# A change to a kernel

A Trainium2 kernel in Tile. Each change is traced through the code before it is run; then its result is given, and at the end why.

## The inputs

From the reference program:

~~~python
kernel_name = 'mk_conv_preact_d2_conv_nchw256_27b024'
~~~

The reference program's inputs, by name, type and shape:

~~~text
x: float32 [8, 256, 64, 64]
L0_conv_w1: float32 [32, 256]
L0_conv_b1: float32 [32]
L0_conv_w2: float32 [32, 256]
L0_conv_b2: float32 [32]
L0_conv_w3: float32 [256, 256]
L0_conv_b3: float32 [256]
L0_conv_bn1_g: float32 [320]
L0_conv_bn1_b: float32 [320]
L0_conv_bn1_m: float32 [320]
L0_conv_bn1_v: float32 [320]
L0_conv_cw1: float32 [32, 320]
L0_conv_bn2_g: float32 [32]
L0_conv_bn2_b: float32 [32]
L0_conv_bn2_m: float32 [32]
L0_conv_bn2_v: float32 [32]
L0_conv_cw2: float32 [288, 32]
L0_conv_cb2: float32 [288]
L1_conv_Wq: float32 [256, 256]
L1_conv_bq: float32 [256]
L1_conv_Wk: float32 [256, 256]
L1_conv_bk: float32 [256]
L1_conv_Wv: float32 [256, 256]
L1_conv_bv: float32 [256]
L1_conv_Wp: float32 [64, 2]
L1_conv_bp: float32 [64]
L1_conv_Wfc: float32 [2304, 256]
L1_conv_w1: float32 [256, 1, 3, 3]
L1_conv_w2: float32 [256, 1, 3, 3]
L1_conv_rate1: float32 []
L1_conv_rate2: float32 []
~~~

## The kernel

This version passes the check below.

~~~python
from contextlib import ExitStack
import numpy as np
import concourse.bass as bass
import concourse.tile as tile
from concourse import mybir
from concourse.masks import make_identity
from concourse._compat import with_exitstack
F32 = mybir.dt.float32
BF16 = mybir.dt.bfloat16
AF = mybir.ActivationFunctionType
ALU = mybir.AluOpType
AX = mybir.AxisListType
PSUM = bass.MemoryType.PSUM
DRAM = bass.MemoryType.DRAM
P = 128
C = 256
NCT = C // P
H = W = 64
HW = H * W
R = 8
BAND = R * W
NB = H // R
GN_EPS = 1e-5
BN_EPS = 1e-5
REL = 32
KK = 9
NQR = P // REL
SR = R // NQR
SHARE = C // REL
PIECE = SR * W
RUN = (SR - 1) * (W + 2) + W
HALF = P // 2
HP = W + 2
HR = R + 2
HEADS = 4
HD = C // HEADS
KA = 7
PAD = KA // 2
WP = W + 2 * PAD
TQ = 8
NT = W // TQ
NQ = TQ * TQ
RP = R + 2 * PAD
KW = TQ + 2 * PAD
NKEY = KW * KW
CHUNK = R * KW
NPROB = 2 * CHUNK
NEG = -1.0e30
TABLES = "natural_log_exp_and_others"
AHEAD = NB + 4
AHEAD0 = AHEAD + NB + 1
STEPS = NCT * NT // 2
TAPS = (((0, 1), (2,)), ((3,), (4,)), ((5,), (6,)), ((7,), (8,))), tuple(((k, k + 1, k + 2), ()) for k in (0, 3, 6))
TAPS_AT = (-1, 1, 3, 5), (0, 2, 4)
PRODUCTS_AT = ((1, 2, 4), (1, 2), (1, 2), (1, 2)), ((7, 14, 10), (9, 17, 13), (12, 20, 16))
CB3, CBQ, CBK, CBP, CWP0, CWP1, CW1, CW2, CBV = 0, 1, 2, 3, 4, 5, 6, 15, 24
NCHAN = 25
PG, PB, PM, PV, PB21, PG2, PB2, PM2, PV2, PCB2 = 0, 3, 6, 9, 12, 13, 14, 15, 16, 17
NPAR = 26
RLOC, RR1, RR2 = 0, WP, WP + 1
NROW = WP + 2
def taps(first, last, i, j):
    r0, r1 = max(first, 1 - i), min(last, H + 1 - i)
    return r0, r1, max(0, 1 - j), min(W, W + 1 - j)
@with_exitstack
def conv_layers_kernel(ctx: ExitStack, tc: tile.TileContext, ins: dict, out: bass.AP):
    nc = tc.nc
    x_in = ins["x"]
    B = x_in.shape[0]
    const = ctx.enter_context(tc.tile_pool(name="const", bufs=1))
    def x_tile(use, b, i):
        bufs = {"xs": 1, "xc": 2, "xr": 2}[use]
        return w0.tile([P, NCT, BAND], F32, tag=use, name=f"{use}_{b}_{i}", bufs=bufs)
    def load_x(b, i, use, t=None):
        t = x_tile(use, b, i) if t is None else t
        nc.sync.dma_start(
            out=t, in_=x_in[b].rearrange("(t p) n -> p t n", p=P)[:, :, i * BAND : (i + 1) * BAND]
        )
        return t
    late = []
    def load(name, shape, src=None, now=True):
        t = const.tile(shape, F32, name=f"c_{name}")
        late.append(lambda: nc.scalar.dma_start(out=t, in_=ins[name] if src is None else src))
        if now:
            late.pop()()
        return t
    nc.scalar.preload_act_table_set(TABLES)
    gmat = load("gmat", [P, P])
    par = load("par", [P, NPAR])
    chan = load("chan", [P, NCT, NCHAN], ins["chan"].rearrange("(t p) n -> p t n", p=P))
    rowp = load("rowp", [P, NROW], ins["rowp"].partition_broadcast(P))
    w12 = load("w12", [P, NCT, 2 * REL], ins["w12"].rearrange("(t p) n -> p t n", p=P))
    w3 = load("w3", [P, NCT, C], ins["w3"].rearrange("(t p) n -> p t n", p=P))
    c1 = load("c1", [P, 3, REL])
    gq = load("gq", [P, P])
    gc = load("gc", [P, NCT, P])
    c2 = load("c2", [P, KK, HALF], now=False)
    wq = load("wq", [P, NCT, C], ins["wq"].rearrange("(t p) n -> p t n", p=P), now=False)
    wk = load("wk", [P, NCT, C], ins["wk"].rearrange("(t p) n -> p t n", p=P), now=False)
    wv = load("wv", [P, NCT, C], ins["wv"].rearrange("(t p) n -> p t n", p=P), now=False)
    wfc_in = ins["wfc"].rearrange("(t p) k n -> p t k n", p=P)
    wfc = load("wfc", [P, NCT, KK - 1, C], wfc_in[:, :, : KK - 1], now=False)
    ident = const.tile([P, P], F32, name="ident")
    make_identity(nc, ident)
    mask = load("mask", [P, NKEY], now=False)
    probs = [const.tile([P, 2, NPROB], F32, name=f"prob_{i}") for i in range(3)]
    x3n = [const.tile([P, R, HP], F32, name=f"x3n_{ct}") for ct in range(NCT)]
    h2n = [const.tile([P, SR, HP], F32, name=f"h2n_{i}") for i in range(2)]
    h2s = const.tile([P, SR, HP], F32, name="h2s")
    for t in probs + x3n + h2n + [h2s]:
        nc.gpsimd.memset(t, 0.0)
    def inverse_root(v):
        nc.scalar.activation(v, v, AF.Ln)
        nc.scalar.activation(v, v, AF.Exp, scale=-0.5)
    def rstd_(out_, var, eps):
        nc.vector.tensor_scalar(out_, var, eps, None, ALU.add)
        inverse_root(out_)
    bn1s = const.tile([P, 3], F32, name="bn1s")
    bn1b = const.tile([P, 3], F32, name="bn1b")
    bn2s = const.tile([P, 1], F32, name="bn2s")
    bn2b = const.tile([P, 1], F32, name="bn2b")
    for s, t, g, b_, m, v, n, p in (
        (bn1s, bn1b, PG, PB, PM, PV, 3, P),
        (bn2s, bn2b, PG2, PB2, PM2, PV2, 1, P),
    ):
        rstd_(s, par[:p, v : v + n], BN_EPS)
        nc.vector.tensor_mul(s, s, par[:p, g : g + n])
        nc.vector.tensor_mul(t, s, par[:p, m : m + n])
        nc.vector.tensor_sub(t, par[:p, b_ : b_ + n], t)
    bq = const.tile([P, NCT], F32, name="bq")
    for ct in range(NCT):
        nc.vector.tensor_scalar(bq[:, ct : ct + 1], chan[:, ct, CBQ : CBQ + 1], HD**-0.5, None, ALU.mult)
    rate1, rate2 = rowp[:, RR1 : RR1 + 1], rowp[:, RR2 : RR2 + 1]
    bv = const.tile([P, NCT], F32, name="bv")
    for ct in range(NCT):
        nc.vector.tensor_mul(bv[:, ct : ct + 1], chan[:, ct, CBV : CBV + 1], rate1)
    loc = rowp[:, RLOC : RLOC + WP]
    pecol = const.tile([P, W], F32, name="pecol")
    perow = const.tile([P, WP], F32, name="perow")
    nc.vector.tensor_scalar(
        pecol, loc[:, PAD : PAD + W], chan[:, 0, CWP0 : CWP0 + 1], chan[:, 0, CBP : CBP + 1], ALU.mult, ALU.add
    )
    nc.vector.tensor_scalar(perow, loc, chan[:, 0, CWP1 : CWP1 + 1], None, ALU.mult)
    stat = ctx.enter_context(tc.tile_pool(name="stat", bufs=2))
    w0 = ctx.enter_context(tc.tile_pool(name="l0", bufs=2))
    w1 = ctx.enter_context(tc.tile_pool(name="l1", bufs=2))
    ps = ctx.enter_context(tc.tile_pool(name="ps", bufs=1, space=PSUM))
    dram = ctx.enter_context(tc.tile_pool(name="dram", bufs=3 * NB, space=DRAM))
    def layer1_loads():
        last = w1.tile([P, NCT, 1, C], F32, tag="oc", name="last", bufs=1)
        for f in late:
            f()
        nc.scalar.dma_start(out=last, in_=wfc_in[:, :, KK - 1 :])
        def first():
            nc.vector.tensor_scalar(wv, wv, rate1, None, ALU.mult)
        def difference(kt):
            nc.vector.tensor_sub(wfc[:, kt], wfc[:, kt], last[:, kt].to_broadcast([P, KK - 1, C]))
        return [first, lambda: difference(0), lambda: difference(1)]
    class Image:
        def __init__(self):
            self.x2, self.x3, self.x3q, self.xg, self.xc, self.x1 = {}, {}, {}, {}, {}, {}
            self.yp, self.vc, self.vd, self.vt, self.xr, self.pe = {}, {}, {}, {}, {}, {}
            self.qb, self.kb, self.hid, self.sums = {}, {}, {}, {}
    images = [Image() for b in range(B)]
    place, later = [0], []
    def after(n, f):
        later.append((place[0] + n, f))
    def advance():
        place[0] += 1
        ready = [f for p, f in later if p <= place[0]]
        later[:] = [d for d in later if d[0] > place[0]]
        for f in ready:
            f()
    def gn_affine(sts, means, name, done):
        n = len(sts)
        mv = stat.tile([P, n, 2], F32, name=f"mv_{name}", tag=f"mv{n}")
        for ct, st in enumerate(sts):
            nc.vector.bn_aggr(mv[:, ct, :], st)
        mean, var = mv[:, :, 0], mv[:, :, 1]
        gm, d, sc, bi = (stat.tile([P, n], F32, name=f"{v}_{name}", tag=f"{v}{n}") for v in ("gm", "d", "sc", "bi"))
        def group_means(v, k):
            pg = ps.tile([P, n], F32, name=f"pg_{name}_{k}", tag="gen", bufs=4)
            nc.tensor.matmul(pg, means, v, start=True, stop=True)
            return pg
        def a1():
            pg = group_means(mean, 0)
            after(2, lambda: a2(pg))
        def a2(pg):
            nc.vector.tensor_copy(gm, pg)
            for ct in range(n):
                c = slice(ct, ct + 1)
                nc.vector.tensor_scalar(d[:, c], pg[:, c], mean[:, c], None, ALU.subtract)
                nc.vector.tensor_scalar(d[:, c], d[:, c], d[:, c], var[:, c], ALU.mult, ALU.add)
            after(5, a3)
        def a3():
            pg = group_means(d, 1)
            after(2, lambda: a4(pg))
        def a4(pg):
            nc.vector.tensor_scalar(sc, pg, GN_EPS, None, ALU.add)
            after(2, a5)
        def a5():
            inverse_root(sc)
            after(4, a6)
        def a6():
            for ct in range(n):
                c = slice(ct, ct + 1)
                nc.vector.tensor_scalar(bi[:, c], gm[:, c], sc[:, c], -1.0, ALU.mult, ALU.mult)
            done(sc, bi)
        after(3, a1)
    def first_stats(b, i, use="xs", t=None, n=9):
        im = images[b]
        if i == 0:
            im.st0 = stat.tile([P, NCT, NB, 6], F32, tag="st", name=f"st0_{b}")
        x = load_x(b, i, use, t)
        def take():
            for ct in range(NCT):
                nc.vector.bn_stats(im.st0[:, ct, i, :], x[:, ct, :])
        after(n, take)
        return x
    def scaled_weights(b):
        im = images[b]
        def scale(sc, bi):
            im.w12s = w0.tile([P, NCT, 2 * REL], F32, tag="w12s", name=f"w12s_{b}", bufs=1)
            im.w3s = w0.tile([P, NCT, C], F32, tag="w3s", name=f"w3s_{b}", bufs=1)
            for kt in range(NCT):
                nc.scalar.activation(im.w12s[:, kt], w12[:, kt], AF.Copy, scale=sc[:, kt : kt + 1])
                nc.scalar.activation(im.w3s[:, kt], w3[:, kt], AF.Copy, scale=sc[:, kt : kt + 1])
            after(5, lambda: through(bi))
        def through(bi):
            pb = ps.tile([P, 1 + NCT], F32, tag="gen", name=f"pb_{b}", bufs=4)
            for m, to, w in ((0, 0, w12), (0, 64, w12), (1, 0, w3[:, :, :P]), (2, 0, w3[:, :, P:])):
                for kt in range(NCT):
                    nc.tensor.matmul(
                        pb[to : to + w.shape[2], m : m + 1], w[:, kt], bi[:, kt : kt + 1],
                        start=(kt == 0), stop=(kt == NCT - 1),
                    )
            after(2, lambda: biases(pb))
        def biases(pb):
            im.bias = w0.tile([P, 1 + NCT], F32, tag="bias", name=f"bias_{b}")
            nc.vector.tensor_add(im.bias[:, 0:1], pb[:, 0:1], par[:, PB21 : PB21 + 1])
            for ct in range(NCT):
                nc.vector.tensor_add(
                    im.bias[:, 1 + ct : 2 + ct], pb[:, 1 + ct : 2 + ct], chan[:, ct, CB3 : CB3 + 1]
                )
        gn_affine([im.st0[:, ct] for ct in range(NCT)], gmat, f"a{b}", scale)
    def small_maps(b, i, home):
        im = images[b]
        p12 = home[:, 2 * P :].rearrange("p (r c) -> p r c", r=R // 2)
        for kt in range(NCT):
            for u in range(2):
                nc.tensor.matmul(
                    p12[64 * u : 64 * u + 64], im.w12s[:, kt, :],
                    im.xc[i][:, kt, u * BAND // 2 : (u + 1) * BAND // 2],
                    start=(kt == 0), stop=(kt == NCT - 1),
                )
        im.x2[i] = w0.tile([P, HR, W], F32, tag="x2", name=f"x2_{b}_{i}", bufs=2)
        return lambda u: write_maps(b, i, p12, u)
    def write_maps(b, i, p12, half):
        im = images[b]
        t, bias = im.x2[i], im.bias
        for u in half:
            r, o = u * R // 2, 64 * u
            for q, (dst, src) in enumerate(((1, 0), (0, 0), (0, 1))):
                n = W - (q != 1)
                nc.scalar.activation(
                    t[32 * q : 32 * q + 32, r + 1 : r + 1 + R // 2, dst : dst + n],
                    p12[o : o + 32, :, src : src + n], AF.Identity, bias=bias[o : o + 32, 0:1],
                )
            nc.scalar.activation(
                t[96:128, r : r + R // 2, :], p12[o + 32 : o + 64], AF.Identity, bias=bias[o + 32 : o + 64, 0:1]
            )
        if half[-1] == 0:
            return
        nc.gpsimd.tensor_copy(t[0:32, 1 : 1 + R, 0:1], t[0:32, 1 : 1 + R, 2:3])
        nc.gpsimd.tensor_copy(t[64:96, 1 : 1 + R, W - 1 : W], t[64:96, 1 : 1 + R, W - 3 : W - 2])
        if i == 0:
            nc.gpsimd.tensor_copy(t[0:96, 0, :], t[0:96, 2, :])
        else:
            nc.gpsimd.tensor_copy(t[0:96, 0, :], im.x2[i - 1][0:96, R, :])
            nc.gpsimd.tensor_copy(im.x2[i - 1][0:96, R + 1, :], t[0:96, 1, :])
        if i == NB - 1:
            nc.gpsimd.tensor_copy(t[0:96, R + 1, :], t[0:96, R - 1, :])
    def value_maps(b, i, mt, alone):
        im = images[b]
        if mt == 0:
            im.x3[i] = dram.tile([C, R, HP], F32, tag="x3", name=f"x3_{b}_{i}")
        p3 = ps.tile([P, BAND], F32, tag="gen", name=f"p3_{b}_{i}_{mt}", bufs=4)
        for kt in range(NCT):
            nc.tensor.matmul(
                p3, im.w3s[:, kt, mt * P : (mt + 1) * P], im.xc[i][:, kt, :],
                start=(kt == 0), stop=(kt == NCT - 1),
            )
        p3 = p3.rearrange("p (r c) -> p r c", r=R)
        bias = im.bias[:, 1 + mt : 2 + mt]
        if b == 0 and i < 2:
            nc.vector.tensor_scalar(x3n[mt][:, :, 1 : 1 + W], p3, bias, None, ALU.add)
        else:
            nc.scalar.activation(x3n[mt][:, :, 1 : 1 + W], p3, AF.Identity, bias=bias)
        queue = nc.scalar if alone else nc.sync
        queue.dma_start(out=im.x3[i][mt * P : (mt + 1) * P], in_=x3n[mt])
    def values_by_group(b, i):
        im = images[b]
        t = im.x3q[i] = w0.tile([P, SHARE, SR + 2, HP], F32, tag="x3q", name=f"x3q_{b}_{i}", bufs=2)
        x3 = {j: im.x3[j].rearrange("(g s) r c -> g s r c", s=SHARE) for j in range(max(i - 1, 0), min(i + 2, NB))}
        for q in range(NQR):
            d = t[q * REL : (q + 1) * REL]
            lo, hi = max(q * SR - 1, 0), min(q * SR + SR + 1, R)
            nc.sync.dma_start(out=d[:, :, lo - q * SR + 1 : hi - q * SR + 1], in_=x3[i][:, :, lo:hi])
            if q == 0 and i == 0:
                nc.gpsimd.memset(d[:, :, 0], 0.0)
            elif q == 0:
                nc.sync.dma_start(out=d[:, :, 0], in_=x3[i - 1][:, :, R - 1])
            if q == NQR - 1 and i == NB - 1:
                nc.gpsimd.memset(d[:, :, SR + 1], 0.0)
            elif q == NQR - 1:
                nc.sync.dma_start(out=d[:, :, SR + 1], in_=x3[i + 1][:, :, 0])
    def x_by_group(b, i, alone):
        tag, pool = ("ex", w1) if alone else ("xg", w0)
        t = pool.tile([P, SHARE, SR, W], F32, tag=tag, name=f"xg_{b}_{i}", bufs=3 if alone else 2)
        images[b].xg[i] = t
        nc.sync.dma_start(out=t.rearrange("p s r c -> p (s r c)"), in_=ins["xg"][b, i])
    def hidden_maps(b, i, alone, gap):
        im = images[b]
        hids = []
        h2 = h2n[i % 2][:, :, :W]
        def hidden(t):
            n = P if t == 0 else 96
            tag, bufs = ("hid", 2) if alone or t < 2 else ("xs", 1)
            hid = w0.tile([P, R, W], F32, tag=tag, name=f"hid_{b}_{i}_{t}", bufs=bufs)
            nc.scalar.activation(
                hid[:n], im.x2[i][:n, t : t + R, :], AF.Relu, bias=bn1b[:n, t : t + 1], scale=bn1s[:n, t : t + 1]
            )
            hids.append(hid)
        def conv(home, first, last, start, stop):
            ph = home[:, 2 * P : 3 * P].rearrange("p (r c) -> p r c", r=SR)
            for t in range(first, last):
                n = P if t == 0 else 96
                for q in range(NQR):
                    nc.tensor.matmul(
                        ph[q * REL : (q + 1) * REL], c1[:n, t], hids[t][:n, q * SR : (q + 1) * SR],
                        start=(t == start), stop=(t == stop),
                    )
            return ph
        def relu(v):
            for a, z in ((0, HALF), (HALF, 0)):
                o, z = slice(a, a + HALF), slice(z, z + HALF)
                nc.scalar.activation(h2s[o, :, :W], v[z], AF.Relu, bias=bn2b[z], scale=bn2s[z])
            nc.scalar.activation(h2, v, AF.Relu, bias=bn2b, scale=bn2s)
        def inner(home):
            ph = conv(home, 0, 3, 0, 2)
            after(1, lambda: relu(ph))
        hidden(0)
        after(3 if alone else 5, lambda: hidden(1))
        if alone:
            home = ps.tile([P, 4 * P], F32, tag="acc", name=f"ph_{b}_{i}")
            after(7, lambda: conv(home, 0, 2, 0, 2))
            after(8, lambda: hidden(2))
            after(12, lambda: after(gap, lambda ph=conv(home, 2, 3, 0, 2): relu(ph)))
        else:
            after(18, lambda: hidden(2))
        return [inner]
    def tap_weights(b, i, u, alone, at):
        im = images[b]
        lots = TAPS[alone][u]
        ks = [k for lot in lots for k in lot]
        n = len(ks)
        pws = [
            ps.tile([P, len(lot), SR * HP], F32, tag="gen", name=f"pw_{b}_{i}_{u}_{r}", bufs=4)
            for r, lot in enumerate(lots) if lot
        ]
        side = [slice(0, HALF), slice(HALF, P)]
        for m in range(len(lots[0])):
            for q in range(2):
                for r, lot in enumerate(lots):
                    if m < len(lot):
                        h2 = (h2n[i % 2] if q == r else h2s)[side[r]].rearrange("p r c -> p (r c)")
                        nc.tensor.matmul(pws[r][side[q], m], c2[side[r], lot[m]], h2, start=True, stop=True)
        weights = [pw[:, m] for pw, lot in zip(pws, lots) for m in range(len(lot))]
        def product(j):
            k = ks[j]
            if alone and j == n - 1:
                prod = w1.tile([P, NCT, RP, W], F32, tag="yp", name=f"prod_{b}_{i}_{k}", bufs=3)
                prod = prod.rearrange("p t r c -> p (t r c)")[:, : SHARE * SR * HP]
                prod = prod.rearrange("p (s n) -> p s n", s=SHARE)
            else:
                prod = w0.tile([P, SHARE, SR * HP], F32, tag="prod", name=f"prod_{b}_{i}_{k}", bufs=3)
            at = k // 3 * HP + k % 3
            nc.vector.scalar_tensor_tensor(
                prod[:, :, :RUN], weights[j][:, :RUN].unsqueeze(1).to_broadcast([P, SHARE, RUN]),
                par[:, PCB2 + k : PCB2 + k + 1],
                im.x3q[i].rearrange("p s r c -> p s (r c)")[:, :, at : at + RUN], ALU.add, ALU.mult,
            )
            if alone and j == n - 1:
                after(9, lambda: gather(prod))
            else:
                nc.gpsimd.tensor_add(im.xg[i], im.xg[i], rows(prod))
            if k == KK - 2 + (not alone):
                if alone:
                    after(15, combine)
                after(16 if alone else 7, take)
        def rows(v):
            return v.rearrange("p s (r c) -> p s r c", c=HP)[..., :W]
        def gather(prod):
            if u == 0:
                im.part = score_tile(f"sum_{b}_{i}").rearrange("p t (s r c) -> p t s r c", r=SR, c=W)
            for t in range(2):
                nc.tensor.matmul(
                    im.part[:, t], ident, rows(prod)[:, t * SHARE // 2 : (t + 1) * SHARE // 2],
                    start=(u == 0), stop=(u == KK // n - 1),
                )
        def combine():
            x = im.xg[i].rearrange("p s r c -> p (s r c)")
            nc.vector.tensor_add(x, im.part.rearrange("p t s r c -> p (t s r c)"), x)
        def take():
            x = im.xg[i]
            if i == 0:
                im.st1 = stat.tile([P, 2 * NB, 6], F32, tag="st1", name=f"st1_{b}")
            for t in range(2):
                v = x[:, t * SHARE // 2 : (t + 1) * SHARE // 2].rearrange("p s r c -> p (s r c)")
                nc.vector.bn_stats(im.st1[:, 2 * i + t, :], v)
            im.x1[i] = dram.tile([NQR, NCT, P, PIECE], F32, tag="x1", name=f"x1_{b}_{i}")
            if alone:
                after(9, lambda: keep(nc.scalar))
            else:
                keep(nc.sync)
        def keep(queue):
            queue.dma_start(
                out=im.x1[i].rearrange("q t (g s) n -> (q t g) (s n)", s=SHARE),
                in_=im.xg[i].rearrange("p s r c -> p (s r c)"),
            )
        for j in range(n):
            after(at[j], lambda j=j: product(j))
    def norm_rows(b):
        im = images[b]
        def keep(sc, bi):
            both = stat.tile([P, 2], F32, name=f"both_{b}", tag="both")
            nc.vector.tensor_copy(both[:, 0:1], sc)
            nc.vector.tensor_copy(both[:, 1:2], bi)
            after(3, lambda: by_channel(both))
        def by_channel(both):
            pg = ps.tile([P, NCT, 2], F32, tag="gen", name=f"pgc_{b}", bufs=4)
            for ct in range(NCT):
                nc.tensor.matmul(pg[:, ct], gc[:, ct], both, start=True, stop=True)
            after(2, lambda: take(pg))
        def take(pg):
            im.aff = stat.tile([P, NCT, 2], F32, name=f"aff_{b}", tag="aff")
            nc.vector.tensor_copy(im.aff, pg)
        gn_affine([im.st1], gq, f"b{b}", keep)
    def load_x1(b, i, ct, to, queue):
        queue.dma_start(
            out=to.rearrange("p (q n) -> p q n", q=NQR),
            in_=images[b].x1[i].rearrange("q t p n -> t p q n")[ct],
        )
    def load_rows(b, i, queue):
        im = images[b]
        yp = im.yp[i] = w1.tile([P, NCT, RP, W], F32, tag="yp", name=f"yp_{b}_{i}", bufs=3)
        def rows(at, j, q, first, last):
            v = yp[:, :, at : at + (last - first) // W].rearrange("p t r c -> p t (r c)")
            queue.dma_start(out=v, in_=im.x1[j][q].rearrange("t p n -> p t n")[:, :, first:last])
        for ct in range(NCT):
            load_x1(b, i, ct, yp[:, ct, PAD : PAD + R].rearrange("p r c -> p (r c)"), queue)
        if i:
            rows(0, i - 1, NQR - 2, PIECE - W, PIECE)
            rows(1, i - 1, NQR - 1, 0, PIECE)
        if i < NB - 1:
            rows(PAD + R, i + 1, 0, 0, PIECE)
            rows(PAD + R + SR, i + 1, 1, 0, W)
    def normalise(b, i, ct):
        im = images[b]
        v = im.yp[i][:, ct, PAD if i == 0 else 0 : PAD + R if i == NB - 1 else RP]
        nc.scalar.activation(v, v, AF.Identity, bias=im.aff[:, ct, 1:2], scale=im.aff[:, ct, 0:1])
    def strided(v, at, *dims):
        return bass.AP(v.tensor, v.offset + at, [v.ap[0], *dims])
    def value_rows(j):
        first, last = (PAD, R + 1) if j == 0 else (0, R) if j < NB else (R - 1, R + PAD)
        return first, last, first if j < NB else 0
    def values(b, j, half):
        im = images[b]
        if half == 0:
            tag, bufs = ("ex", 3) if (b, j) == (0, 1) else ("vc", 1)
            im.vc[j] = w1.tile([P, R // 2, C], F32, tag=tag, name=f"vc_{b}_{j}", bufs=bufs)
        vc, yp = im.vc[j], im.yp[min(j, NB - 1)]
        first, last, _ = value_rows(j)
        pv = ps.tile([P, 2, C], F32, tag="gen", name=f"pv_{b}_{j}_{half}", bufs=4)
        for g in range(2):
            r = first + 4 * half + 2 * g
            if r >= last:
                break
            for kt in range(NCT):
                nc.tensor.matmul(
                    pv[:, g], yp[:, kt, r : r + 2].rearrange("p r c -> p (r c)"), wv[:, kt],
                    start=(kt == 0), stop=(kt == NCT - 1),
                )
            n = g + 1
        def take():
            nc.scalar.copy(vc[:, 2 * half : 2 * half + n], pv[:, :n])
        return take
    def store_values(b, j):
        im = images[b]
        vc = im.vc[j]
        vd = im.vd[j] = dram.tile([R + 1, WP, C], F32, tag="v", name=f"vd_{b}_{j}")
        first, last, at = value_rows(j)
        count = (last - first) // 2
        for p in range(2):
            to = vd[at + p : at + p + 2 * count - 1 : 2, PAD : PAD + W]
            nc.sync.dma_start(out=to.rearrange("u c n -> c u n"), in_=vc[p * W : (p + 1) * W, :count])
        for d in range(1, PAD + 1):
            for to, c in ((PAD - d, d), (PAD + W - 1 + d, W - 1 - d)):
                o = vd[at : at + 2 * count, to].rearrange("(u p) n -> p u n", p=2)
                nc.sync.dma_start(out=o, in_=vc[c : c + W + 1 : W, :count])
    def mirror_rows(b, j):
        vd = images[b].vd[j]
        for d in range(1, PAD + 1):
            to, at = (PAD - d, PAD + d) if j == 0 else (PAD + d, PAD - d)
            nc.sync.dma_start(out=vd[to], in_=vd[at])
    def value_tile(b, j, u):
        im = images[b]
        vd = im.vd[j]
        vt = im.vt[j, u] = w1.tile([CHUNK, 2, C], F32, tag="vt", name=f"vt_{b}_{j}_{u}", bufs=11)
        at, n = (0, R) if j < NB else (1, 2 * PAD)
        for g in range(2):
            c0 = (2 * u + g) * TQ
            nc.sync.dma_start(out=vt[: n * KW, g], in_=vd[at : at + n, c0 : c0 + KW])
    def new_keys(i):
        return 2 * PAD if i else PAD, PAD + R if i == NB - 1 else KW
    def position(b, i):
        first, last = new_keys(i)
        n, a = last - first, i * R + first
        pe = images[b].pe[i] = w1.tile([P, KW - PAD, W], F32, tag="pe", name=f"pe_{b}_{i}", bufs=1)
        if b:
            nc.sync.dma_start(out=pe[:, :n], in_=kept[i])
            return
        nc.gpsimd.tensor_add(
            pe[:, :n],
            pecol.unsqueeze(1).to_broadcast([P, n, W]),
            perow[:, a : a + n].unsqueeze(2).to_broadcast([P, n, W]),
        )
        kept[i] = dram.tile([P, n, W], F32, tag=f"pe{i}", name=f"pe_{i}", bufs=1)
        after(9, lambda: nc.sync.dma_start(out=kept[i], in_=pe[:, :n]))
    kept = {}
    def key_block(b, i, ct):
        im = images[b]
        if (i, ct) not in im.kb:
            kb = im.kb[i, ct] = w1.tile([P, KW, WP], F32, tag="kb", name=f"kb_{b}_{i}_{ct}", bufs=3)
            if i:
                nc.gpsimd.tensor_copy(kb[:, : 2 * PAD], im.kb[i - 1, ct][:, R:])
    def queries(b, i, ct):
        im = images[b]
        nm = f"{b}_{i}_{ct}"
        key_block(b, i, ct)
        qb = im.qb[i, ct] = w1.tile([P, NT, TQ, TQ], F32, tag="qb", name=f"qb_{nm}")
        pq = ps.tile([P, R, W], F32, tag="gen", name=f"pq_{nm}", bufs=4)
        for kt in range(NCT):
            nc.tensor.matmul(
                pq, wq[:, kt, ct * P : (ct + 1) * P], im.yp[i][:, kt, PAD : PAD + R],
                start=(kt == 0), stop=(kt == NCT - 1),
            )
        nc.scalar.activation(
            qb.rearrange("p t r c -> p r t c"), pq.rearrange("p r (t c) -> p r t c", c=TQ),
            AF.Identity, bias=bq[:, ct : ct + 1], scale=HD**-0.5,
        )
    def keys(b, i, ct):
        im = images[b]
        first, last = new_keys(i)
        key_block(b, i, ct)
        kb, pe = im.kb[i, ct], im.pe[i]
        bk = chan[:, ct, CBK : CBK + 1]
        pieces = []
        for a in range(first, last, R):
            n = min(R, last - a)
            pk = ps.tile([P, R, W], F32, tag="gen", name=f"pk_{b}_{i}_{ct}_{a}", bufs=4)
            for kt in range(NCT):
                nc.tensor.matmul(
                    pk[:, :n], wk[:, kt, ct * P : (ct + 1) * P], im.yp[i][:, kt, a : a + n],
                    start=(kt == 0), stop=(kt == NCT - 1),
                )
            pieces.append((a, n, pk))
        def finish():
            for a, n, pk in pieces:
                nc.vector.scalar_tensor_tensor(
                    kb[:, a : a + n, PAD : PAD + W], pk[:, :n], bk, pe[:, a - first : a - first + n],
                    ALU.add, ALU.add,
                )
                for d in range(1, PAD + 1):
                    src = (W, n), (W - 1 - 2 * d, 2)
                    nc.vector.scalar_tensor_tensor(
                        strided(kb, a * WP + PAD - d, (WP, n), (W - 1 + 2 * d, 2)), strided(pk, d, *src), bk,
                        strided(pe, (a - first) * W + d, *src), ALU.add, ALU.add,
                    )
            if i in (0, NB - 1):
                after(2, reflect)
        def reflect():
            for d in range(1, PAD + 1):
                to, at = (PAD - d, PAD + d) if i == 0 else (last - 1 + d, last - 1 - d)
                nc.scalar.copy(kb[:, to], kb[:, at])
        return finish
    half = [slice(0, HD), slice(HD, P)]
    turn = [0]
    def score_tile(nm):
        return ps.tile([P, 2, 512], F32, tag="sco", name=f"sco_{nm}")
    def scores(b, i, ct, m, sco):
        im = images[b]
        qb, kb = im.qb[i, ct], im.kb[i, ct]
        for t in range(2):
            for h in range(2):
                c0 = (2 * m + t) * TQ
                nc.tensor.matmul(
                    score_of(sco, h, m)[half[t]], qb[half[h], 2 * m + t].rearrange("p r c -> p (r c)"),
                    kb[half[h], :, c0 : c0 + KW], start=True, stop=True,
                )
    def score_of(sco, h, m):
        return sco[:, h, m % 2 * NKEY : (m % 2 + 1) * NKEY]
    def masked(nm, m, sco):
        prob = probs[turn[0] % len(probs)]
        turn[0] += 1
        nmax = w1.tile([P, 2], F32, tag="nmax", name=f"nmax_{nm}", bufs=4)
        for h in range(2):
            nc.vector.tensor_tensor_reduce(
                prob[:, h, :NKEY], score_of(sco, h, m), mask, -1.0, 3.0e38, ALU.add, ALU.min, nmax[:, h : h + 1]
            )
        return prob, nmax
    def exponentials(nm, prob, nmax):
        tot = w1.tile([P, 2], F32, tag="tot", name=f"tot_{nm}", bufs=4)
        for h in range(2):
            nc.scalar.activation(
                prob[:, h, :NKEY], prob[:, h, :NKEY], AF.Exp, bias=nmax[:, h : h + 1], scale=-1.0,
                accum_out=tot[:, h : h + 1],
            )
        return tot
    def probabilities(prob, tot):
        nc.vector.reciprocal(tot, tot)
        for h in range(2):
            nc.scalar.activation(prob[:, h, :NKEY], prob[:, h, :NKEY], AF.Copy, scale=tot[:, h : h + 1])
    def transposed(nm, prob):
        ptp = ps.tile([CHUNK, 2, 2, P], F32, tag="gen", name=f"ptp_{nm}", bufs=4)
        for h in range(2):
            for ch in range(2):
                nc.tensor.transpose(ptp[:, h, ch], prob[:, h, ch * CHUNK : (ch + 1) * CHUNK], ident)
        pt = w1.tile([CHUNK, 2, 2, P], F32, tag="pt", name=f"pt_{nm}")
        nc.scalar.copy(pt, ptp)
        return pt
    def weighted_values(b, i, ct, m, pt, po):
        im = images[b]
        po = po[:, m % 2]
        for t in range(2):
            for ch in range(2):
                n = min(R, WP - (i + ch) * R) * KW
                for h in range(2):
                    nc.tensor.matmul(
                        po[half[h], :, t * TQ : (t + 1) * TQ],
                        im.vt[i + ch, m][:n, t, (2 * ct + h) * HD : (2 * ct + h + 1) * HD],
                        pt[:n, h, ch, t * NQ : (t + 1) * NQ],
                        start=(ch == 0), stop=(ch == 1),
                    )
        return po
    def small_tile(nm):
        return ps.tile([P, 4 * P], F32, tag="small", name=f"small_{nm}")
    def weigh_steps(steps, home):
        po = home[:, : 2 * P].rearrange("p (s r c) -> p s r c", s=2, r=R)
        return [(a, weighted_values(*a, pt, po)) for a, pt in steps]
    def add_values(b, i, ct, m, po):
        x = images[b].xr[i][:, ct].rearrange("p (r c) -> p r c", r=R)[:, :, 2 * m * TQ : 2 * (m + 1) * TQ]
        nc.vector.scalar_tensor_tensor(x, po, bv[:, ct : ct + 1], x, ALU.add, ALU.add)
    def depthwise_begin(b, i, ct):
        im = images[b]
        r0 = i * R
        nm = f"{b}_{i}_{ct}"
        yp = im.yp[i]
        lo, hi = (r0 + 1 if i else 0), min(r0 + R + 1, H)
        hid = im.hid[i, ct] = w1.tile([P, R + 2, W], F32, tag="hid1", name=f"hid1_{nm}", bufs=3)
        if i:
            nc.scalar.copy(hid[:, 0:2], im.hid[i - 1, ct][:, R : R + 2])
        for ra0, rb0 in ((lo, lo + 1), (lo + 1, hi)) if i == 0 else ((lo, hi),):
            acc = ps.tile([P, R, W], F32, tag="acc", name=f"acc1_{nm}_{ra0}")
            nc.scalar.activation(
                acc[:, : rb0 - ra0], yp[:, ct, PAD + ra0 - r0 : PAD + rb0 - r0], AF.Copy,
                scale=chan[:, ct, CW1 + 4 : CW1 + 5],
            )
            def tap(k, acc=acc, ra0=ra0, rb0=rb0):
                ra, rb, ca, cb = taps(ra0, rb0, k // 3, k % 3)
                o = acc[:, ra - ra0 : rb - ra0, ca:cb]
                dr, dc = k // 3 - 1 + PAD - r0, k % 3 - 1
                nc.vector.scalar_tensor_tensor(
                    o, yp[:, ct, ra + dr : rb + dr, ca + dc : cb + dc],
                    chan[:, ct, CW1 + k : CW1 + k + 1], o, ALU.mult, ALU.add,
                )
            def relu(acc=acc, ra0=ra0, rb0=rb0):
                nc.scalar.activation(hid[:, ra0 - r0 + 1 : rb0 - r0 + 1, :], acc[:, : rb0 - ra0], AF.Relu)
            ks = [k for k in range(KK) if k != 4 and taps(ra0, rb0, k // 3, k % 3)[0] < taps(ra0, rb0, k // 3, k % 3)[1]]
            if rb0 < hi:
                for k in ks:
                    tap(k)
                relu()
        return [lambda k=k: tap(k) for k in ks], relu
    def depthwise_middle(b, i, ct):
        r0 = i * R
        hid = images[b].hid[i, ct]
        acc = ps.tile([P, R, W], F32, tag="acc", name=f"acc2_{b}_{i}_{ct}")
        nc.scalar.activation(acc, hid[:, 1 : R + 1, :], AF.Copy, scale=chan[:, ct, CW2 + 4 : CW2 + 5])
        def tap(k):
            ra, rb, ca, cb = taps(r0, r0 + R, k // 3, k % 3)
            o = acc[:, ra - r0 : rb - r0, ca:cb]
            dr, dc = k // 3 - r0, k % 3 - 1
            nc.vector.scalar_tensor_tensor(
                o, hid[:, ra + dr : rb + dr, ca + dc : cb + dc],
                chan[:, ct, CW2 + k : CW2 + k + 1], o, ALU.mult, ALU.add,
            )
        return [lambda k=k: tap(k) for k in range(KK) if k != 4], acc
    def depthwise_end(b, i, ct, acc):
        oc = w1.tile([P, BAND], F32, tag="oc", name=f"oc_{b}_{i}_{ct}", bufs=1)
        nc.scalar.activation(oc, acc.rearrange("p r c -> p (r c)"), AF.Copy, scale=rate2)
        return oc
    def branch_weights(b, i, ct, m, j, ex):
        pf = ps.tile([P, R, W], F32, tag="gen", name=f"pf_{b}_{i}_{ct}_{m}_{j}", bufs=4)
        for kt in range(NCT):
            nc.tensor.matmul(
                pf, wfc[:, kt, 2 * m + j, ct * P : (ct + 1) * P],
                images[b].yp[i][:, kt, PAD : PAD + R],
                start=(kt == 0), stop=(kt == NCT - 1),
            )
        nc.scalar.activation(ex[:, j].rearrange("p (r c) -> p r c", r=R), pf, AF.Exp)
    def dynamic_sum(b, i, ct, ex, oc):
        tot = w1.tile([P, BAND], F32, tag="tots", name=f"tot_{b}_{i}_{ct}", bufs=1)
        xr = images[b].xr[i]
        engine = nc.vector if (b, i, ct) == (B - 1, NB - 1, NCT - 1) else nc.gpsimd
        engine.tensor_add(tot, ex[:, 1], ex[:, 0])
        def limit():
            engine.tensor_scalar(tot, tot, 1.0, 1.0e37, ALU.add, ALU.min)
        late = 2 if (i, ct) == (NB - 1, 0) else 0
        if late:
            after(5, limit)
        else:
            limit()
        rec = w1.tile([P, BAND // 2], F32, tag="rec", name=f"rec_{b}_{i}_{ct}", bufs=1)
        def quotient(u):
            v = tot[:, u * BAND // 2 : (u + 1) * BAND // 2]
            nc.vector.reciprocal(rec, v)
            after(1, lambda: engine.tensor_mul(v, v, rec))
        def weigh():
            engine.tensor_mul(oc, oc, tot)
            engine.tensor_add(xr[:, ct], xr[:, ct], oc)
            if ct == NCT - 1:
                after(6, store)
        def store():
            nc.sync.dma_start(
                out=out[b].rearrange("(t p) n -> p t n", p=P)[:, :, i * BAND : (i + 1) * BAND], in_=xr
            )
        after(9 + late, lambda: quotient(0))
        after(13 + late // 2, lambda: quotient(1))
        after(15 + late // 2, weigh)
    def beside(g, s):
        b, i = divmod(g, NB)
        bn, inx = divmod(g + 1, NB)
        head, mid, end = [], [], []
        early = i in (0, NB - 1)
        if g >= 0:
            if s == 2:
                mid.append(lambda: keys(b, i, 1) if early else queries(b, i, 1))
            if s == 3 and early:
                head.append(lambda: queries(b, i, 1))
            if s == 3 and not early:
                head.append(lambda: keys(b, i, 1))
        edge = inx in (0, NB - 1)
        if 0 <= g + 1 < B * NB:
            if s == 5 - edge:
                mid.append(lambda: position(bn, inx))
            if s == 6:
                mid.append(lambda: keys(bn, inx, 0) if edge else queries(bn, inx, 0))
            if s == 7:
                head.append(lambda: queries(bn, inx, 0) if edge else keys(bn, inx, 0))
        made = [(b, i + 2, (4, 5))] if g >= 0 and i < NB - 1 else []
        if i == NB - 1 and 0 <= b + 1 < B:
            made = [(b + 1, 0, (3, 4)), (b + 1, 1, (5, 7 if g >= 0 else 6))]
        for bb, j, d in made:
            if s in d and (j < NB or s == d[0]):
                mid.append(lambda bb=bb, j=j, d=d: values(bb, j, d.index(s)))
            if s == d[1]:
                end.append(lambda bb=bb, j=j: store_values(bb, j))
            if s == d[1] + 1 and j in (0, NB):
                end.append(lambda bb=bb, j=j: mirror_rows(bb, j))
            if s == 7 and j != 1:
                for u in range(NT // 2):
                    end.append(lambda bb=bb, j=j, u=u: value_tile(bb, j, u))
        if g >= 0 and i == 0 and s in (0, 2):
            for u in (s, s + 1):
                mid.append(lambda u=u: value_tile(b, 1, u))
        nxt = [(b, i + 2, 0)] if g > 0 and i + 2 < NB else [(0, 2, 5)] if g == -1 else []
        if i == NB - 1 and 0 <= b + 1 < B:
            nxt += [(b + 1, 0, 0), (b + 1, 1, 2)]
        for bb, ii, d in nxt:
            if s == d:
                queue = nc.sync if d < 5 else nc.scalar
                end.append(lambda bb=bb, ii=ii, queue=queue: load_rows(bb, ii, queue))
            if s in (d + 1, d + 2):
                end.append(lambda bb=bb, ii=ii, d=d: normalise(bb, ii, s - d - 1))
        alone = g < 0
        if 0 <= g + AHEAD < B * NB:
            bq_, iq = divmod(g + AHEAD, NB)
            if alone and s == 0:
                mid.append(lambda: small_maps(bq_, iq, small_tile(f"{bq_}_{iq}"))((0, 1)))
            if s == (2 if alone else 0):
                (mid if alone else end).append(lambda: value_maps(bq_, iq, 0, alone))
            if s == (3 if alone else 1):
                mid.append(lambda: value_maps(bq_, iq, 1, alone))
        if 0 <= g + AHEAD - 1 < B * NB and s == (2 if alone else 1):
            bh, ih = divmod(g + AHEAD - 1, NB)
            def hidden():
                parts = hidden_maps(bh, ih, alone, 4 if g < -1 else 8)
                if not alone:
                    convs.extend(parts)
            end.append(hidden)
        for gt, st in ((g, s), (g + 1, s - STEPS)):
            front = gt < -1
            if 0 <= gt + AHEAD - 2 < B * NB and st in TAPS_AT[front]:
                u = TAPS_AT[front].index(st)
                end.append(
                    lambda gt=gt, u=u, front=front: tap_weights(
                        *divmod(gt + AHEAD - 2, NB), u, front, PRODUCTS_AT[front][u]
                    )
                )
        return head, mid, end
    def steer(g, s):
        b, i = divmod(g, NB)
        if s == (2 if g >= 0 else 3) and i == NB - 2 and 0 <= b + 1 < B:
            norm_rows(b + 1)
        n = g + AHEAD + 1
        if s == 2 and n % NB == 0 and 0 < n < B * NB:
            scaled_weights(n // NB)
        if s == (3 if g < -1 else 2) and g + AHEAD0 < B * NB:
            first_stats(*divmod(g + AHEAD0, NB), n=15 if g >= -1 else 40 if g > -AHEAD else 60)
        if s == 5 and 0 <= g + 1 < B * NB:
            bn, inx = divmod(g + 1, NB)
            xr = images[bn].xr[inx] = x_tile("xr", bn, inx)
            for ct in range(NCT):
                load_x1(bn, inx, ct, xr[:, ct], nc.sync)
        if s == (0 if g < 0 else 4) and 0 <= g + 1 + AHEAD < B * NB:
            bn, inx = divmod(g + 1 + AHEAD, NB)
            if inx not in images[bn].xc:
                images[bn].xc[inx] = load_x(bn, inx, "xc")
        if s == 5 and 0 <= g - 1 + AHEAD < B * NB:
            values_by_group(*divmod(g - 1 + AHEAD, NB))
        if s == 4 and 0 <= g - 1 + AHEAD < B * NB:
            x_by_group(*divmod(g - 1 + AHEAD, NB), g < -2)
    with tc.manual_schedule():
        for i, use in enumerate(("xc", "xc", "xr", "xr", "xs", None, None, None)):
            t = None
            if use is None:
                t = w1.tile([P, NCT, RP, W], F32, tag="yp", name=f"x_{i}", bufs=3)
                t = t.rearrange("p t r c -> p t (r c)")[:, :, :BAND]
            x = first_stats(0, i, use, t)
            if use == "xc":
                images[0].xc[i] = x
            advance()
        for r in range(NB, AHEAD0 - AHEAD):
            first_stats(*divmod(r, NB))
        for _ in range(10):
            advance()
        scaled_weights(0)
        for _ in range(32):
            advance()
        for n, f in zip((10, 40, 70), layer1_loads()):
            after(n, f)
        pending, before, conv, convs, maps = [], None, None, [], []
        for g in range(-AHEAD, B * NB):
            b, i = divmod(g, NB)
            for s in range(STEPS):
                ct, m = divmod(s, NT // 2)
                head, mid, end = beside(g, s)
                if s == 1:
                    mid, maps = maps + mid, []
                steer(g, s)
                if g >= 0:
                    nm = f"{b}_{i}_{ct}_{m}"
                    weighted = []
                    if m % 2 == 0:
                        sco = score_tile(nm)
                        for e in range(2):
                            scores(b, i, ct, m + e, sco)
                        small = small_tile(nm)
                        weighted, pending = weigh_steps(pending, small), []
                        if s == 0 and g + AHEAD < B * NB:
                            write = small_maps(*divmod(g + AHEAD, NB), small)
                            mid.append(lambda write=write: write((0,)))
                            maps.append(lambda write=write: write((1,)))
                        if s == 6 and convs:
                            convs.pop()(small)
                        if before is not None:
                            pending.append((before[:-1], transposed(nm, before[-1])))
                    prob, nmax = masked(nm, m, sco) if m % 2 == 0 else odd
                    for a, po in weighted:
                        add_values(*a, po)
                ahead = [f() for f in head]
                if g >= 0:
                    tot = exponentials(nm, prob, nmax)
                advance()
                for f in ahead:
                    if f:
                        f()
                if g >= 0:
                    ex, exb = w1.tile([P, 2, BAND], F32, tag="ex", name=f"ex_{nm}", bufs=3), ex if m else None
                    branch_weights(b, i, ct, m, 0, ex)
                    if m % 2:
                        pending.append((before[:-1], transposed(nm, before[-1])))
                    if m in (0, 2):
                        todo = list(conv[0])
                    for _ in range(1 + m % 2):
                        todo.pop(0)()
                advance()
                if g >= 0:
                    probabilities(prob, tot)
                rest = [f() for f in mid]
                advance()
                for f in rest:
                    if f:
                        f()
                if g >= 0:
                    for _ in range(2 if m % 2 == 0 else len(todo)):
                        todo.pop(0)()
                    before = (b, i, ct, m, prob)
                advance()
                if g >= 0:
                    branch_weights(b, i, ct, m, 1, ex)
                    if exb is not None:
                        after(4, lambda ex=ex, exb=exb: nc.gpsimd.tensor_add(ex, ex, exb))
                    if m == 1:
                        conv[1]()
                        conv = depthwise_middle(b, i, ct)
                    if m == NT // 2 - 1:
                        oc = depthwise_end(b, i, ct, conv[1])
                        after(4, lambda a=(b, i, ct, ex, oc): dynamic_sum(*a))
                if s % 4 == 3 and 0 <= (g * NCT + ct + 1) < B * NB * NCT:
                    gn, cn = divmod(g * NCT + ct + 1, NCT)
                    conv = depthwise_begin(*divmod(gn, NB), cn)
                advance()
                for f in end:
                    f()
                if g >= 0 and m % 2 == 0:
                    odd = masked(f"{b}_{i}_{ct}_{m + 1}", m + 1, sco)
                advance()
        for last in (before, None):
            for a, po in weigh_steps(pending, small_tile(f"end{last is None}")):
                add_values(*a, po)
            pending = [] if last is None else [(last[:-1], transposed("end", last[-1]))]
        for _ in range(40):
            advance()
def _layout(inputs):
    a = {k.replace("L0_conv_", "a_").replace("L1_conv_", "b_"): np.asarray(v) for k, v in inputs.items()}
    f = np.float32
    arr = {"x": a["x"].reshape(a["x"].shape[0], C, HW)}
    quarters = arr["x"].reshape(-1, REL, SHARE, NB, NQR, PIECE)
    arr["xg"] = quarters.transpose(0, 3, 4, 1, 2, 5).reshape(-1, NB, P, SHARE * PIECE)
    arr["w12"] = np.concatenate([a["a_w2"].T, a["a_w1"].T], axis=1)
    arr["w3"] = a["a_w3"].T
    def branch(v):
        o = np.zeros((P, 3) + v.shape[1:], f)
        u = v[REL:].reshape((REL, 3, 3) + v.shape[1:])
        o[:96] = np.moveaxis(u, 2, 0).reshape((96, 3) + v.shape[1:])
        o[96:, 0] = v[:REL]
        return o
    arr["c1"] = branch(a["a_cw1"].T)
    quarter = np.tile(np.eye(REL, dtype=f) / NQR, (NQR, 1))
    arr["gq"] = np.tile(quarter, (1, NQR))
    arr["gc"] = np.repeat(quarter, SHARE, axis=1).reshape(P, NCT, P)
    par = np.zeros((P, NPAR), f)
    for at, n in ((PG, "g"), (PB, "b"), (PM, "m"), (PV, "v")):
        par[:, at : at + 3] = branch(a[f"a_bn1_{n}"])
    par[:, PB21] = np.concatenate([a["a_b2"], a["a_b1"]] * 2)
    for at, n in ((PG2, "g"), (PB2, "b"), (PM2, "m"), (PV2, "v")):
        par[:, at] = np.tile(a[f"a_bn2_{n}"], NQR)
    par[:, PCB2 : PCB2 + KK] = np.tile(a["a_cb2"].reshape(REL, KK), (NQR, 1))
    arr["par"] = par
    c2 = a["a_cw2"].reshape(REL, KK, REL).transpose(2, 1, 0)
    arr["c2"] = np.zeros((P, KK, HALF), f)
    for q in range(NQR):
        o = q * REL % HALF
        arr["c2"][q * REL : (q + 1) * REL, :, o : o + REL] = c2
    chan = np.zeros((C, NCHAN), f)
    chan[:, CB3] = a["a_b3"]
    chan[:, CBQ] = a["b_bq"]
    chan[:, CBK] = a["b_bk"]
    chan[:, CBV] = a["b_bv"]
    chan[:, CBP] = np.tile(a["b_bp"], HEADS)
    chan[:, CWP0 : CWP0 + 2] = np.tile(a["b_Wp"], (HEADS, 1))
    chan[:, CW1 : CW1 + KK] = a["b_w1"].reshape(C, KK)
    chan[:, CW2 : CW2 + KK] = a["b_w2"].reshape(C, KK)
    arr["chan"] = chan
    arr["wq"], arr["wk"], arr["wv"] = a["b_Wq"].T, a["b_Wk"].T, a["b_Wv"].T
    arr["wfc"] = a["b_Wfc"].reshape(C, KK, C)[:, [0, 1, 2, 3, 5, 6, 7, 8, 4]].transpose(2, 1, 0)
    loc = np.pad(np.linspace(-1.0, 1.0, W, dtype=f), PAD, mode="reflect")
    arr["rowp"] = np.concatenate(
        [loc, a["b_rate1"].reshape(1), a["b_rate2"].reshape(1)]
    )
    arr["gmat"] = np.kron(np.eye(P // 8, dtype=f), np.full((8, 8), 0.125, f))
    q, k = np.arange(NQ), np.arange(NKEY)
    dr = k[None] // KW - q[:, None] // TQ
    dc = k[None] % KW - q[:, None] % TQ
    inside = (dr >= 0) & (dr < KA) & (dc >= 0) & (dc < KA)
    arr["mask"] = np.tile(np.where(inside, 0.0, NEG).astype(f), (2, 1))
    return {n: np.ascontiguousarray(v) for n, v in arr.items()}
def kernel(**inputs):
    import concourse.bacc as bacc
    from concourse.bass_utils import run_bass_kernel_spmd
    arrays = _layout(inputs)
    nc = bacc.Bacc("TRN2", target_bir_lowering=False, num_devices=1)
    aps = {
        n: nc.dram_tensor(f"in_{n}", a.shape, mybir.dt.from_np(a.dtype), kind="ExternalInput").ap()
        for n, a in arrays.items()
    }
    shape = arrays["x"].shape
    out = nc.dram_tensor("out_x", shape, F32, kind="ExternalOutput").ap()
    with tile.TileContext(nc) as tc:
        conv_layers_kernel(tc, aps, out)
    r = run_bass_kernel_spmd(nc, [{f"in_{n}": a for n, a in arrays.items()}], core_ids=[0])
    return r.results[0]["out_x"].reshape(shape[0], C, H, W)
~~~

## The check

Each version is built for the chip and then run in the instruction-level simulator with its race detector on. The run must end, and the outputs must be finite and agree with the reference within bounds. A version can fail by a data race, a semaphore race, a deadlock, NaN or inf, wrong values, a read of memory that it has not written, or a refusal by the build. The simulator fills memory that was never written with NaN and refuses most reads of bytes that still belong to an earlier tile. Tile gives a tile its slot at its first write; tiles of one tag take their slots in the order in which the code first writes them, while other ready work may be reordered; a deadlock over slots is found when the kernel is built.

## Change 1, to the kernel above

~~~diff
--- before.py
+++ after.py
@@ -89,7 +89,7 @@
     par = load("par", [P, NPAR])
     chan = load("chan", [P, NCT, NCHAN], ins["chan"].rearrange("(t p) n -> p t n", p=P))
     rowp = load("rowp", [P, NROW], ins["rowp"].partition_broadcast(P))
-    w12 = load("w12", [P, NCT, 2 * REL], ins["w12"].rearrange("(t p) n -> p t n", p=P))
+    w12 = load("w12", [P, NCT, 4 * REL], ins["w12"].rearrange("(t p) n -> p t n", p=P))
     w3 = load("w3", [P, NCT, C], ins["w3"].rearrange("(t p) n -> p t n", p=P))
     c1 = load("c1", [P, 3, REL])
     gq = load("gq", [P, P])
@@ -200,7 +200,7 @@
             after(2, a5)
         def a5():
             inverse_root(sc)
-            after(4, a6)
+            after(7, a6)
         def a6():
             for ct in range(n):
                 c = slice(ct, ct + 1)
@@ -209,10 +209,10 @@
         after(3, a1)
     def first_stats(b, i, use="xs", t=None, n=9):
         im = images[b]
-        if i == 0:
-            im.st0 = stat.tile([P, NCT, NB, 6], F32, tag="st", name=f"st0_{b}")
         x = load_x(b, i, use, t)
         def take():
+            if i == 0:
+                im.st0 = stat.tile([P, NCT, NB, 6], F32, tag="st", name=f"st0_{b}", bufs=1)
             for ct in range(NCT):
                 nc.vector.bn_stats(im.st0[:, ct, i, :], x[:, ct, :])
         after(n, take)
@@ -223,15 +223,15 @@
             im.w12s = w0.tile([P, NCT, 2 * REL], F32, tag="w12s", name=f"w12s_{b}", bufs=1)
             im.w3s = w0.tile([P, NCT, C], F32, tag="w3s", name=f"w3s_{b}", bufs=1)
             for kt in range(NCT):
-                nc.scalar.activation(im.w12s[:, kt], w12[:, kt], AF.Copy, scale=sc[:, kt : kt + 1])
+                nc.scalar.activation(im.w12s[:, kt], w12[:, kt, : 2 * REL], AF.Copy, scale=sc[:, kt : kt + 1])
                 nc.scalar.activation(im.w3s[:, kt], w3[:, kt], AF.Copy, scale=sc[:, kt : kt + 1])
             after(5, lambda: through(bi))
         def through(bi):
             pb = ps.tile([P, 1 + NCT], F32, tag="gen", name=f"pb_{b}", bufs=4)
-            for m, to, w in ((0, 0, w12), (0, 64, w12), (1, 0, w3[:, :, :P]), (2, 0, w3[:, :, P:])):
+            for m, w in enumerate((w12, w3[:, :, :P], w3[:, :, P:])):
                 for kt in range(NCT):
                     nc.tensor.matmul(
-                        pb[to : to + w.shape[2], m : m + 1], w[:, kt], bi[:, kt : kt + 1],
+                        pb[:, m : m + 1], w[:, kt], bi[:, kt : kt + 1],
                         start=(kt == 0), stop=(kt == NCT - 1),
                     )
             after(2, lambda: biases(pb))
@@ -826,9 +826,10 @@
         n = g + AHEAD + 1
         if s == 2 and n % NB == 0 and 0 < n < B * NB:
             scaled_weights(n // NB)
-        if s == (3 if g < -1 else 2) and g + AHEAD0 < B * NB:
-            first_stats(*divmod(g + AHEAD0, NB), n=15 if g >= -1 else 40 if g > -AHEAD else 60)
-        if s == 5 and 0 <= g + 1 < B * NB:
+        if s == (6 if g < 2 - AHEAD else 3 if g < -1 else 2) and g + AHEAD0 < B * NB:
+            first_stats(*divmod(g + AHEAD0, NB), n=15 if g >= -1 else 28 if g == 1 - AHEAD else 40)
+        first = g == -1
+        if s == 5 + first and 0 <= g + 1 < B * NB:
             bn, inx = divmod(g + 1, NB)
             xr = images[bn].xr[inx] = x_tile("xr", bn, inx)
             for ct in range(NCT):
@@ -837,7 +838,7 @@
             bn, inx = divmod(g + 1 + AHEAD, NB)
             if inx not in images[bn].xc:
                 images[bn].xc[inx] = load_x(bn, inx, "xc")
-        if s == 5 and 0 <= g - 1 + AHEAD < B * NB:
+        if s == 5 - first and 0 <= g - 1 + AHEAD < B * NB:
             values_by_group(*divmod(g - 1 + AHEAD, NB))
         if s == 4 and 0 <= g - 1 + AHEAD < B * NB:
             x_by_group(*divmod(g - 1 + AHEAD, NB), g < -2)
@@ -852,7 +853,7 @@
                 images[0].xc[i] = x
             advance()
         for r in range(NB, AHEAD0 - AHEAD):
-            first_stats(*divmod(r, NB))
+            first_stats(*divmod(r, NB), n=11)
         for _ in range(10):
             advance()
         scaled_weights(0)
@@ -949,7 +950,7 @@
     arr = {"x": a["x"].reshape(a["x"].shape[0], C, HW)}
     quarters = arr["x"].reshape(-1, REL, SHARE, NB, NQR, PIECE)
     arr["xg"] = quarters.transpose(0, 3, 4, 1, 2, 5).reshape(-1, NB, P, SHARE * PIECE)
-    arr["w12"] = np.concatenate([a["a_w2"].T, a["a_w1"].T], axis=1)
+    arr["w12"] = np.concatenate([a["a_w2"].T, a["a_w1"].T] * 2, axis=1)
     arr["w3"] = a["a_w3"].T
     def branch(v):
         o = np.zeros((P, 3) + v.shape[1:], f)
~~~

### Trace

1. Hunks in order.
 - `w12` goes from [P, 2, 64] to [P, 2, 128] in `const`.
 - `a5` schedules `a6` 7 places later instead of 4.
 - `st0` is created inside `take`, tag "st", `bufs=1` instead of the pool's 2.
 - The `w12s` scaling reads columns :64.
 - `through` runs three products over all 128 rows of `pb` instead of four with row offsets.
 - `first_stats` moves to s=6 for g=-12 and -11, with new delays.
 - At g=-1 the `xr` loads move to s=6 and `values_by_group` to s=4.
 - The prologue call takes n=11.
 - `_layout` repeats the `w12` columns twice.

2. Shapes. `[a_w2.T, a_w1.T] * 2` on axis 1 gives 256x128, which rearranges to the tile [128, 2, 128]. The first 64 columns equal the old tensor, so `w12[:, kt, : 2 * REL]` fits `im.w12s[:, kt]`, [P, 64].

3. Does `through` still put the same numbers in `pb`? Column 0, rows 0-63 and rows 64-127, formerly came from two matmuls with the same 64 weights; one matmul with doubled columns writes both. Columns 1 and 2 use `w3` halves of width 128, as before. The three groups share a bank, and the Trainium skill's PSUM page says a `first_mm` clears the bank's bits but not its data. Each group runs kt=0, 1 and closes before the next one starts, so the cleared bits cost nothing. `biases` reads all 128 rows, and all are written.

4. Does `bufs=1` on "st" stall or lose statistics? Prologue: image 0's loads come at places 0..7, with takes at 9..16; `im.st0` is made at place 9, before the take of i=1 at 10. Image 1's first piece is called at place 8 with n=11, so its take is at 19. Ten advances reach 18, where `scaled_weights(0)` issues both `bn_aggr` on st0_0. Only at 19 is st0_1 first written. With the old n=9 the take would be at 17, before the aggregation, and one slot would then be awaited by an instruction ahead of its releaser on VectorE; n=11 closes that.

5. Middle trip. Each s has six advances, each g 48. Image 2, i=0 is r=16, g=-5, s=3, n=40: take at 18+40=58 from the start of g=-5. `scaled_weights(1)` needs n=8, g=-5, s=2, place 12, ahead of 58. Its last input r=15 is g=-6, take at 58-48=10, ahead of 12. For a third boundary, g=3, s=2: `scaled_weights(2)` precedes `first_stats` in `steer`, and that take is 15 places later; r=23 at g=2 is taken at 27 of that trip. Every aggregate precedes the next image's first write, if such images exist.

6. "xs" has one slot. xs_1_0 is loaded at place 8 while xs_0_4 is taken at 13: the sync queue waits for a VectorE read whose own load was issued earlier, so no cycle. Main loop begins at T=50. g=-12: load T+36, take T+76. g=-11: load T+84, take T+112. g=-10: load T+114, take T+154. g=-9: load T+162. Each take now precedes the next load. At the end, g=-2 takes at 58, which is 10 in g=-1, whose load is at 12.

7. Is the longer `a5` delay too late for a reader? From its call, `a6` is at +21 (3+2+5+2+2+7), `through` +26, `biases` +28. Image 0: 18+28=46; the prologue ends at 50, and `small_maps` for band 0 comes after that. Image 1: 12+28=40 in g=-5; first use is at 48. The single `w12s`/`w3s` slot is rewritten at 33; the last `value_maps` of the old image is at s=3, about place 20. `norm_rows`: `im.aff` at +26, that is 38 for g>=0, 44 for g=-2; `normalise` first runs at s=1 of the next trip, place 59.

8. Do the moved "gen" tiles make PE wait on a later instruction? `pgc` at place 36 is requested with two `pw` tiles live, read at 36 and 37. Then `ptp` is copied at once and `pf` takes the slot of the `pw` read at 36. `pgc` itself is read at 38, before a fourth successor needs its slot. `pb` at 38-40 follows both products. No cycle appears.

9. g=-1, `values_by_group` at s=4 for r=10 reads x3 of bands 1, 2, 3. Band 3 is r=11: `value_maps` at g=-1, s=2 and s=3, both in `mid`, so both stores are traced before s=4 and Tile orders the load behind them. The two-slot "x3q" reuses r=8's slot: its last product is at 29+20=49 in g=-2, place 1 of g=-1, against 24 now. The reader comes at s=7.

10. `xr` at s=6 is first read by `add_values` in g=0. `images[0].x1[0]` was kept long before. The old x tile in its slot was read by `bn_stats` in the prologue.

11. Space: net growth is 512-384=128 bytes. Bytes per partition: const 43992, stat 1344, w0 70040, w1 96048, total 211424. Rounding small tiles up to 32 bytes adds about 1120, giving 212544 against about 208 KiB. This fits by a few hundred bytes, though the Trainium skill gives 208 only as approximate.

12. Forecast: no fault was found. The riskiest access is the first write of st0_1 into the single "st" slot, closed by `first_stats(*divmod(r, NB), n=11)`, which lands after `scaled_weights(0)`. The tight SBUF total is the remaining risk. A pass is expected.

Verdict before the run: it passes the check (chance of passing: 88 in 100).

### Result

The version passed the check.

## Why change 1 passed

A near version deadlocked:

~~~text
DeadlockException: Deadlock detected!
Tile xs_1_1_259 (needed by I-260, InstDMACopy from kernel.py::76) is waiting for a slot of tag 'xs' of pool 'l0' (bufs=1); all of that tag's slots are held by xs_1_0_162.
Tile st0_1_181 (needed by I-182, InstBNStats from kernel.py::217) is waiting for a slot of tag 'st' of pool 'stat' (bufs=1); all of that tag's slots are held by st0_0_164.
If the tiles on a line above must be live at the same time, raise bufs= for their tag or give some of them another tag.
  line 1012, in kernel: with tile.TileContext(nc) as tc:
~~~

From that version to this one:

~~~diff
--- before.py
+++ after.py
@@ -854,5 +854,5 @@
             advance()
         for r in range(NB, AHEAD0 - AHEAD):
-            first_stats(*divmod(r, NB))
+            first_stats(*divmod(r, NB), n=11)
         for _ in range(10):
             advance()
~~~

The tightest place is the single "st" slot. The pool had two buffers; this change gives the tag `bufs=1` and makes `st0` inside `take`, so image 1's tile must not be written before image 0's is aggregated.

The prologue's only call for image 1 comes at place 8. Ten advances end at place 18, where `scaled_weights(0)` runs `nc.vector.bn_aggr(mv[:, ct, :], st)` on `st0_0`. With `first_stats(*divmod(r, NB), n=11)` the first `bn_stats` into `st0_1` comes at 19, after the release.

The near version used the default `n=9`: that write came at 17. Under `tc.manual_schedule()` I-182 then stood ahead of the `bn_aggr` that frees `st0_0`, on the same engine. The message names the wait: `st0_1` waits for a slot held by `st0_0`. Its other line follows from it: I-182 is the first of the two reads of `xs_1_0` in `take`, so that tile is not released and `xs_1_1` gets no slot.

The deciding rule comes from the code's order plus the message: in a fixed engine order, the last reader of a one-slot tile must precede the next tile's first write when both are on the same engine. Later images, if the batch has them, keep it: 12 against 58 at g=-5, and 12 against 27 at g=3.

On a chip. No chip run of this version is shown, and a pass in the simulator leaves that open.

The trace in hindsight. The forecast was right. Step 4 decided it: 17 against 18 against 19, which the near version's message confirms.

Step 7, "first use is at 48": `small_maps` runs from `mid`, after two advances, so at 50; the margin over 40 remains.

Step 8, "`pb` at 38-40 follows both products": true at g=3, but at g=-5 the front schedule issues a `pw` tile at 29 with products at 41, 45 and 49. That tile is live beside `pb`; it holds one of four slots, so no cycle follows. The same step's `pgc` at 36 is the case g>=0; at g=-2 `norm_rows` starts at 18, so `pgc` is at 42, beside one `pw` tile read at 41, 45 and 49.

Step 6 leaves out that `hidden(2)` also uses "xs" for g>=0, at 29, after the take at 27.

Step 11's total recounts to 211424, and 212544 padded. The build accepted it, which settles that doubt.

To carry over. When a change cuts a tag to one slot in a fixed schedule, count, for every generation and the prologue too, the place of the old tile's last read and of the new tile's first write on that engine.
